# Per-turn scratch output and ordering of the Scalar engine's statistics passes in the gated group-norm kernel

A Trainium2 kernel in raw Bass, reviewed for correctness before it was run.

## The reference

~~~python
import numpy as np
import jax
import jax.numpy as jnp
def _softmax(x, axis=-1):
    return jax.nn.softmax(x, axis=axis)
def _gelu(x):
    return jax.nn.gelu(x, approximate=True)
def _silu(x):
    return jax.nn.silu(x)
def _sigmoid(x):
    return jax.nn.sigmoid(x)
def _layernorm(x, axis=-1, eps=1e-5):
    m = jnp.mean(x, axis=axis, keepdims=True)
    v = jnp.var(x, axis=axis, keepdims=True)
    return (x - m) / jnp.sqrt(v + eps)
def _scatter_add(tgt, idx, src, axis=0):
    return tgt.at[idx].add(src)
def _segment_sum(src, seg, n):
    return jax.ops.segment_sum(src, seg, n)
kernel_name = 'mk_conv_preact_d1_conv_nhwc64_5b561b'
def setup_inputs(seed: int = 0):
    np.random.seed(seed)
    _w = jnp.asarray
    def _rec_inputs():
        import jax
        import jax.numpy as jnp
        _gk = jax.random.key(seed)
        x = -8.268e-05 + 0.9999 * jax.random.normal(jax.random.fold_in(_gk, 1), (16, 224, 224, 64), jnp.float32)
        return x
    x = _rec_inputs()
    def _L0_conv_setup():
        import jax, jax.numpy as jnp
        import numpy as np
        K = 1254
        key = jax.random.key(seed)
        k1, k2 = jax.random.split(key)
        x = jax.random.normal(k1, (16, 224, 224, 64), dtype=jnp.float32)
        gating_kernel = jax.random.normal(k2, (2, 2, 64, 1), dtype=jnp.float32) * 0.05
        return {'x': x, 'gating_kernel': gating_kernel}
    _L0_conv_all = _L0_conv_setup()
    _L0_conv_in = {k: v for k, v in _L0_conv_all.items() if k in ('gating_kernel', )}
    del _L0_conv_all
    return {
        "x": x,
        "L0_conv_gating_kernel": _L0_conv_in["gating_kernel"],
    }
def reference(x, L0_conv_gating_kernel):
    import jax
    import jax.numpy as jnp
    def _L0_conv_ref(x, gating_kernel):
        import jax, jax.numpy as jnp
        import numpy as np
        K = 1254
        B, H, W, C = x.shape
        kh, kw = (gating_kernel.shape[0], gating_kernel.shape[1])
        g = jax.lax.conv_general_dilated(x, gating_kernel, window_strides=(kh, kw), padding='VALID', dimension_numbers=('NHWC', 'HWIO', 'NHWC'))[..., 0]
        Ho, Wo = (g.shape[1], g.shape[2])
        n = Ho * Wo
        flat = g.reshape(B, n)
        values, indices = jax.lax.top_k(flat, K)
        batch_idx = jnp.arange(B)[:, None]
        gate = jnp.zeros((B, n), dtype=x.dtype).at[batch_idx, indices].add(values)
        gate = gate.reshape(B, Ho, Wo)
        gate_full = jnp.broadcast_to(gate[:, :, None, :, None], (B, Ho, kh, Wo, kw)).reshape(B, H, W)
        return x * gate_full[..., None]
    def _gn(v, G=32, eps=1e-5):
        B_, H_, W_, C_ = v.shape
        g = v.reshape(B_, H_, W_, G, C_ // G)
        m = jnp.mean(g, axis=(1, 2, 4), keepdims=True)
        s = jnp.var(g, axis=(1, 2, 4), keepdims=True)
        return ((g - m) / jnp.sqrt(s + eps)).reshape(v.shape)
    def _ln_c(v, eps=1e-6):
        m = jnp.mean(v, axis=-1, keepdims=True)
        s = jnp.var(v, axis=-1, keepdims=True)
        return (v - m) / jnp.sqrt(s + eps)
    def _ln_t(v, eps=1e-5):
        m = jnp.mean(v, axis=-1, keepdims=True)
        s = jnp.var(v, axis=-1, keepdims=True)
        return (v - m) / jnp.sqrt(s + eps)
    def _to_tokens(v):
        B_, H_, W_, C_ = v.shape
        return v.reshape(B_, H_ * W_, C_)
    def _from_tokens(t, like):
        return t.reshape(like.shape)
    x = x + _L0_conv_ref(_gn(x), L0_conv_gating_kernel)
    return x
_drawn_inputs = setup_inputs
def setup_inputs(seed=0):
    import zlib
    import numpy as np
    out = dict(_drawn_inputs(seed))
    spreads = {}
    factors = {}
    for name, (base, spread) in spreads.items():
        noise = np.random.default_rng([zlib.crc32(name.encode()), seed]).standard_normal(out[name].shape)
        drawn = base * np.exp(spread * noise) if base else spread * noise
        out[name] = jnp.asarray(drawn.astype(out[name].dtype))
    for name, factor in factors.items():
        out[name] = (out[name] * factor).astype(out[name].dtype)
    return out
~~~

## The kernel before

This version failed with a data race:

~~~text
RaceCondition: Single-core race (core 0)
WRITE(unused) without proper synchronization with prior op WRITE(unused) which is Activation instruction #1, but this WRITE is only synchronized with Activation instructions through #0.
Prior Instruction I-1037 : ACT Activation wait:S[turn_ready]>=1 out=[dt.bfloat16@unused_set:[[896, 128], [1, 896]], dt.float32@sums_set:[[56, 128], [1, 1]]] in=[dt.float32@turned_set:[[1792, 128], [1, 896]], 0, 1, 0] func=ActivationFunctionType.Identity 
Current Instruction I-1038 : ACT Activation out=[dt.bfloat16@unused_set:[[896, 128], [1, 896]], dt.float32@sums_set+28:[[56, 128], [1, 1]]] in=[dt.float32@turned_set:[[1792, 128], [1, 896]], 0, 1, 0] func=ActivationFunctionType.Square  update:S[turn_done]++1
~~~

~~~python
from contextlib import ExitStack
import numpy as np
import concourse.bass as bass
import concourse.mybir as mybir
F32 = mybir.dt.float32
BF16 = mybir.dt.bfloat16
I32 = mybir.dt.int32
ALU = mybir.AluOpType
ACT = mybir.ActivationFunctionType
AX = mybir.AxisListType
TOP = 1254
GROUPS = 32
EPS = 1e-5
BITS = 32
class Image:
    def __init__(self, half, odd, first=False):
        self.half, self.odd, self.first = half, odd, first
    def count(self, each, plus):
        return self.half * (2 * each) + (each * self.odd + plus)
    def uses(self, each):
        return self.half * each + each
    @property
    def number(self):
        return self.half * 2 + self.odd
    def next(self):
        return Image(self.half + 1, 0) if self.odd else Image(self.half, 1)
def gating_kernel(nc, x, weights, out):
    IMAGES, HEIGHT, WIDTH, CH = x.shape
    P = 128
    PA, PB = 16, 8
    ROWS = HEIGHT // PA
    CHUNKS = ROWS // 2
    BLOCKS = WIDTH // PB // 2
    STRIP = 2 * CH
    ROW = BLOCKS * STRIP
    GATES = CHUNKS * BLOCKS
    SQ = 32
    QUADS = P // SQ
    TURN = ROW // 2
    TURNS = 4
    IMG_TURNS = CHUNKS * TURNS
    PART = BLOCKS * GROUPS
    NORM = HEIGHT * WIDTH * (CH // GROUPS)
    SHARED = 2
    PRIVATE = ROWS - SHARED
    PAD = 32
    assert P == PA * PB and IMAGES % 2 == 0 and PART <= 512
    VECTOR_ORDER = [6, 0, 4]
    VECTOR_LATE = VECTOR_ORDER[-1]
    POOL_CHUNKS = [1, 2, 3, 5]
    TABLE_ORDER = [1, 6, 0, 2, 3, 4, 5]
    STORE_ORDER = [1, 0, 2, 3, 4, 5]
    AT_ONCE = 4
    LATE_TURNS = 4
    ctx = ExitStack()
    with ctx:
        def sb(name, shape, dt=F32):
            return ctx.enter_context(nc.sbuf_tensor(name, shape, dt))
        def psum(name, shape):
            return ctx.enter_context(nc.psum_tensor(name, shape, F32))
        def sem(name):
            return ctx.enter_context(nc.semaphore(name))
        xbuf = sb("xbuf", [P, 2 * PRIVATE + SHARED, ROW])
        parts = sb("parts", [P, GATES, GROUPS])
        turned = sb("turned", [P, 2, TURN])
        unused = sb("unused", [P, TURN], BF16)
        pool_tables = sb("pool_tables", [P, 2, PART])
        spread = sb("spread", [P, 2, BLOCKS, GROUPS])
        identity = sb("identity", [P, P])
        ones = sb("ones", [P, P])
        ones_bf = sb("ones_bf", [P, P], BF16)
        row_before = sb("row_before", [P, PA, PB], BF16)
        band_same = sb("band_same", [P, PA, PB], BF16)
        band_before = sb("band_before", [P, PA, PB], BF16)
        quad_same = sb("quad_same", [P, QUADS, SQ], BF16)
        combine_w = sb("combine_w", [P, QUADS, SQ])
        in_group = sb("in_group", [P, GROUPS // 2])
        group_w = sb("group_w", [P, 2, 2, 2, QUADS, GROUPS])
        diagonal = sb("diagonal", [P, SQ])
        w_col = sb("w_col", [P, 2, 2, 2])
        w_group = sb("w_group", [P, GROUPS])
        gate_pad = sb("gate_pad", [P, 8, PAD])
        gate_t = sb("gate_t", [P, 2 * P])
        sums = sb("sums", [P, 2, 2, ROWS])
        sums2 = sb("sums2", [P, 2, 2])
        own = sb("own", [P, 1])
        group_sums = sb("group_sums", [P, 2, GROUPS])
        stat = sb("stat", [P, 5, GROUPS])
        deviation = sb("deviation", [P, GROUPS])
        shift = sb("shift", [P, 1])
        gates = sb("gates", [P, GATES])
        picked = sb("picked", [P, GATES], BF16)
        equal = sb("equal", [P, GATES], BF16)
        scanned = sb("scanned", [P, GATES], BF16)
        zeros = sb("zeros", [P, GATES], BF16)
        candidate = sb("candidate", [P, 1], I32)
        flip = sb("flip", [P, 1], I32)
        count = sb("count", [P, 1], BF16)
        eq_rows = sb("eq_rows", [P, CHUNKS], BF16)
        eq_cum = sb("eq_cum", [P, CHUNKS], BF16)
        eq_before = sb("eq_before", [P, CHUNKS], BF16)
        room = sb("room", [P, 1])
        limit = sb("limit", [P, CHUNKS])
        combine_ps = [psum(f"combine_ps{i}", [P, 512]) for i in range(2)]
        scale_ps = psum("scale_ps", [P, 512])
        offset_ps = psum("offset_ps", [P, 512])
        parts_ps = [psum(f"parts_ps{i}", [P, 512]) for i in range(2)]
        misc_ps = psum("misc_ps", [P, 512])
        sums_ps = misc_ps[:, 0:2 * GROUPS].rearrange("p (s g) -> p s g", s=2)
        norm_ps = misc_ps[:, 64:64 + 2 * GROUPS].rearrange("p (s g) -> p s g", s=2)
        total_ps = misc_ps[:, 128:129]
        above_ps = misc_ps[:, 129:130]
        before_ps = misc_ps[:, 136:136 + CHUNKS]
        gate_ps = misc_ps[:, 256:512]
        w_loaded = sem("w_loaded")
        settled = sem("settled")
        loaded = [[sem(f"loaded{o}_{c}") for c in range(CHUNKS)] for o in range(2)]
        stored = [[sem(f"stored{o}_{c}") for c in range(CHUNKS)] for o in range(2)]
        const_step = sem("const_step")
        w_ready = sem("w_ready")
        w_summed = sem("w_summed")
        turn_ready = sem("turn_ready")
        turn_done = sem("turn_done")
        part_done = sem("part_done")
        combine_ready = sem("combine_ready")
        combine_done = sem("combine_done")
        combine_read = sem("combine_read")
        parts_copied = sem("parts_copied")
        sums_ready = sem("sums_ready")
        sums_added = sem("sums_added")
        var_ready = sem("var_ready")
        dev_ready = sem("dev_ready")
        step = sem("step")
        combined = sem("combined")
        count_ready = sem("count_ready")
        total_ready = sem("total_ready")
        ties_ready = sem("ties_ready")
        ties_added = sem("ties_added")
        gate_ready = sem("gate_ready")
        gate_turned = sem("gate_turned")
        gate_copied = sem("gate_copied")
        scale_ready = sem("scale_ready")
        offset_ready = sem("offset_ready")
        vec_scaled = sem("vec_scaled")
        vec_applied = sem("vec_applied")
        tables_copied = sem("tables_copied")
        pool_scaled = sem("pool_scaled")
        pool_applied = sem("pool_applied")
        NV, NP = len(VECTOR_ORDER), len(POOL_CHUNKS)
        def slot(odd, row):
            return ROWS + row if odd and row < PRIVATE else row
        def x_row(odd, row):
            return xbuf[:, slot(odd, row), :]
        def rows_of(chunk):
            return [2 * chunk, 2 * chunk + 1]
        DMA_COUNT = 2 * 16
        def dram_row(t, image, row):
            v = t[image.number].rearrange("(a t) (b w) c -> a b t (w c)", a=PA, b=PB)
            return v[:, :, row, :]
        def load(eng, image, chunk, row):
            s = slot(image.odd, row)
            eng.dma_start(xbuf[:, s, :], dram_row(x, image, row))\
               .then_inc(loaded[image.odd][chunk], 16)
        def store(eng, image, chunk, row):
            s = slot(image.odd, row)
            eng.dma_start(dram_row(out, image, row), xbuf[:, s, :])\
               .then_inc(stored[image.odd][chunk], 16)
        def run(phase, turns, eng):
            last = IMAGES // 2 - 1
            first = Image(0, 0, True)
            if turns:
                for k in range(IMG_TURNS):
                    turns(first, k)
            phase(first, None, Image(0, 1))
            with eng.Fori(0, last) as t:
                phase(Image(t, 1), Image(t, 0), Image(t + 1, 0))
                phase(Image(t + 1, 0), Image(t, 1), Image(t + 1, 1))
            phase(Image(last, 1), Image(last, 0), None)
        block = ctx.enter_context(nc.Block())
        @block.sync
        def _(sp):
            with nc.allow_non_contiguous_dma("256 weights, once"):
                for i in range(QUADS):
                    for kh in range(2):
                        sp.dma_start(w_col[i * SQ:(i + 1) * SQ, kh], weights[kh].rearrange(
                            "kw (h u) o -> u kw (h o)", u=SQ)).then_inc(w_loaded, 16)
            def load_chunk(image, chunk, part=None):
                for n, row in enumerate(rows_of(chunk)):
                    if part is None or n == part:
                        load(sp, image, chunk, row)
            def settle():
                sp.sem_inc(settled, 1)
            def store_chunk(image, chunk):
                if chunk in POOL_CHUNKS:
                    sp.wait_ge(pool_applied, image.count(4 * NP, 4 * POOL_CHUNKS.index(chunk) + 4))
                else:
                    sp.wait_ge(vec_applied, image.count(4 * NV, 4 * VECTOR_ORDER.index(chunk) + 4))
                settle()
                for row in rows_of(chunk):
                    store(sp, image, chunk, row)
            def freed(image, chunk):
                sp.wait_ge(stored[image.odd][chunk], image.uses(DMA_COUNT))
                settle()
            def phase(image, load1, load2):
                image1 = image.next()
                image2 = image1.next()
                store_chunk(image, 6)
                if load1:
                    freed(image, 6)
                    load_chunk(image1, 6)
                for c in STORE_ORDER:
                    store_chunk(image, c)
                    if load2:
                        freed(image, c)
                        load_chunk(image2, c)
            first, second = Image(0, 0, True), Image(0, 1)
            for c in range(CHUNKS):
                load_chunk(first, c)
            for c in range(6):
                load_chunk(second, c)
            phase(first, True, True)
            last = IMAGES // 2 - 1
            with sp.Fori(0, last - 1) as t:
                phase(Image(t, 1), True, True)
                phase(Image(t + 1, 0), True, True)
            phase(Image(last - 1, 1), True, True)
            phase(Image(last, 0), True, False)
            phase(Image(last, 1), False, False)
            for odd in range(2):
                for c in range(CHUNKS):
                    freed(Image(last, odd), c)
        CONSTS = 12 + 1 + 4 * 3 + 2 + 8 * 4 + 5 + 1
        @block.gpsimd
        def _(pool):
            n = 0
            def done(ins):
                nonlocal n
                n += 1
                ins.then_inc(const_step, 1)
                pool.wait_ge(const_step, n)
            for t, v in ((identity, 0.0), (ones, 1.0), (ones_bf, 1.0), (row_before, 1.0), (band_same, 1.0),
                         (band_before, 1.0), (in_group, 1.0), (diagonal, 0.0), (gate_pad, 0.0), (zeros, 0.0),
                         (quad_same, 1.0), (group_w, 1.0)):
                done(nc.gpsimd.memset(t[:], v))
            def keep(t, base, step_q, pattern):
                done(nc.gpsimd.affine_select(out=t, in_=t, compare_op=ALU.is_ge, fill=0.0, base=base,
                                             pattern=pattern, channel_multiplier=step_q))
            def one_at_zero(t, base, pattern):
                done(nc.gpsimd.affine_select(out=t, in_=t, compare_op=ALU.not_equal, fill=1.0, base=base,
                                             pattern=pattern, channel_multiplier=1))
            one_at_zero(identity[:, :], 0, [[-1, P]])
            for j in range(0, P, 32):
                one_at_zero(diagonal[j:j + 32, :], 0, [[-1, SQ]])
                keep(in_group[j:j + 32, :], 0, 1, [[-2, GROUPS // 2]])
                keep(in_group[j:j + 32, :], 1, -1, [[2, GROUPS // 2]])
            keep(quad_same[:], 0, 1, [[-SQ, QUADS], [0, SQ]])
            keep(quad_same[:], SQ - 1, -1, [[SQ, QUADS], [0, SQ]])
            for kh in (0, 1):
                for kw in (0, 1):
                    for h in (0, 1):
                        w = group_w[:, kh, kw, h]
                        keep(w, 0, 1, [[-SQ, QUADS], [0, GROUPS]])
                        keep(w, SQ - 1, -1, [[SQ, QUADS], [0, GROUPS]])
                        keep(w, SQ * h, 1, [[-SQ, QUADS], [-2, GROUPS]])
                        keep(w, 1 - SQ * h, -1, [[SQ, QUADS], [2, GROUPS]])
            keep(band_same[:], 0, 1, [[-PB, PA], [0, PB]])
            keep(band_same[:], PB - 1, -1, [[PB, PA], [0, PB]])
            keep(row_before[:], 0, 1, [[-PB, PA], [0, PB]])
            keep(row_before[:], -1, -1, [[PB, PA], [1, PB]])
            keep(band_before[:], -1, -1, [[PB, PA], [0, PB]])
            done(nc.gpsimd.memset(gate_pad[:, :, BLOCKS:BLOCKS + 1], 1.0))
            def views(odd, chunk):
                for row in (0, 1):
                    r = x_row(odd, 2 * chunk + row).rearrange("p (n w g t) -> p w n g t", n=BLOCKS, w=2, t=2)
                    for w in (0, 1):
                        yield r[:, w]
            def table(j):
                return pool_tables[:, j, :].rearrange("p (n g) -> p n g", g=GROUPS).unsqueeze(3)\
                    .to_broadcast([P, BLOCKS, GROUPS, 2])
            def phase(image, chunks):
                for k in chunks:
                    pool.wait_ge(tables_copied, image.count(2 * NP, 2 * k + 1))
                    for v in views(image.odd, POOL_CHUNKS[k]):
                        nc.gpsimd.tensor_tensor(v, v, table(0), ALU.mult).then_inc(pool_scaled, 1)
                    pool.wait_ge(tables_copied, image.count(2 * NP, 2 * k + 2))
                    for j, v in enumerate(views(image.odd, POOL_CHUNKS[k])):
                        pool.wait_ge(pool_scaled, image.count(4 * NP, 4 * k + j + 1))
                        nc.gpsimd.tensor_tensor(v, v, table(1), ALU.add).then_inc(pool_applied, 1)
            assert n == CONSTS, n
            with pool.Fori(0, IMAGES // 2) as t:
                phase(Image(t, 0), range(NP))
                phase(Image(t, 1), range(NP))
        @block.scalar
        def _(act):
            def turn(image, k):
                y, row, h = turned[:, k % 2, :], k // 2, k % 2
                act.wait_ge(turn_ready, image.count(IMG_TURNS, k + 1))
                nc.scalar.activation(unused[:, :], y, ACT.Identity, accum_out=sums[:, 0, h, row:row + 1])
                nc.scalar.activation(unused[:, :], y, ACT.Square,
                                     accum_out=sums[:, 1, h, row:row + 1]).then_inc(turn_done, 1)
                if k % TURNS == 1 and k > 1:
                    copy_parts(image, k // TURNS - 1)
                if k == IMG_TURNS - 1:
                    copy_parts(image, CHUNKS - 1)
            def copy_parts(image, c):
                act.wait_ge(part_done, image.count(IMG_TURNS, TURNS * (c + 1)))
                if c == 0 and not image.first:
                    act.wait_ge(combined, image.count(1, 0))
                nc.scalar.activation(parts[:, c * BLOCKS:(c + 1) * BLOCKS, :],
                                     parts_ps[(c + image.odd * CHUNKS) % 2][:, 0:PART]
                                     .rearrange("p (n g) -> p n g", g=GROUPS),
                                     ACT.Identity).then_inc(parts_copied, 1)
            def pool_tables_copy(image, k):
                n = TABLE_ORDER.index(POOL_CHUNKS[k])
                if k or not image.first:
                    act.wait_ge(pool_applied, image.count(4 * NP, 4 * k))
                for ready, ps, j in ((scale_ready, scale_ps, 0), (offset_ready, offset_ps, 1)):
                    act.wait_ge(ready, image.count(CHUNKS, n + 1))
                    nc.scalar.activation(pool_tables[:, j, :], ps[:, 0:PART], ACT.Identity)\
                      .then_inc(tables_copied, 1)
            def phase(image, before, after):
                act.wait_ge(var_ready, image.count(1, 1))
                nc.scalar.activation(deviation[:, :], stat[:, 2, :], ACT.Sqrt).then_inc(dev_ready, 1)
                if before:
                    pool_tables_copy(before, 2)
                if after:
                    for k in range(8):
                        turn(after, k)
                if before:
                    pool_tables_copy(before, 3)
                if after:
                    for k in range(8, IMG_TURNS - LATE_TURNS):
                        turn(after, k)
                pool_tables_copy(image, 0)
                pool_tables_copy(image, 1)
                if after:
                    for k in range(IMG_TURNS - LATE_TURNS, IMG_TURNS):
                        turn(after, k)
            run(phase, turn, act)
            final = Image(IMAGES // 2 - 1, 1)
            pool_tables_copy(final, 2)
            pool_tables_copy(final, 3)
        @block.tensor
        def _(pe):
            pe.wait_ge(const_step, CONSTS)
            pe.wait_ge(w_ready, 1)
            for n in range(8):
                w = group_w[:, n // 4, n // 2 % 2, n % 2].rearrange("p i g -> p (i g)")
                mm = nc.tensor.matmul(misc_ps[:, 0:P], ones[:, :], w, start=n == 0, stop=n == 7)
            mm.then_inc(w_summed, 1)
            def turn(image, k):
                chunk, row, h = k // TURNS, k // 2 % 2, k % 2
                if k % TURNS == 0 and (chunk >= 2 or not image.first):
                    pe.wait_ge(parts_copied, image.count(CHUNKS, chunk - 1))
                pe.wait_ge(turn_ready, image.count(IMG_TURNS, k + 1))
                y = turned[:, k % 2, :].rearrange("p (n w v) -> p w n v", w=2, v=SQ)
                for kw in (0, 1):
                    mm = nc.tensor.matmul(parts_ps[(chunk + image.odd * CHUNKS) % 2][:, 0:PART],
                                          group_w[:, row, kw, h].rearrange("p i g -> p (i g)"), y[:, kw],
                                          start=(k % TURNS == 0 and kw == 0), stop=(k % TURNS == TURNS - 1 and kw == 1))
                mm.then_inc(part_done, 1)
            def tables(image, n):
                chunk = TABLE_ORDER[n]
                q, half = chunk % 4, chunk // 4
                for ready, ps, j in ((scale_ready, scale_ps, 0), (offset_ready, offset_ps, 1)):
                    if n or not image.first:
                        prev = TABLE_ORDER[n - 1]
                        if prev in POOL_CHUNKS:
                            pe.wait_ge(tables_copied, image.count(2 * NP, 2 * POOL_CHUNKS.index(prev) + j + 1 - (0 if n else 2 * NP)))
                        else:
                            pe.wait_ge(vec_scaled if j == 0 else vec_applied,
                                       image.count(4 * NV, 4 * VECTOR_ORDER.index(prev) + 4))
                    nc.tensor.matmul(ps[:, 0:PART], gate_t[q * 32:q * 32 + BLOCKS + 1, half * P:(half + 1) * P],
                                     spread[q * 32:q * 32 + BLOCKS + 1, j, :, :].rearrange("p n g -> p (n g)"),
                                     start=True, stop=True).then_inc(ready, 1)
            def phase(image, before, after):
                pe.wait_ge(sums_ready, image.count(1, 1))
                nc.tensor.matmul(misc_ps[:, 0:2 * GROUPS], ones[:, :], group_sums[:, :, :].rearrange("p s g -> p (s g)"),
                                 start=True, stop=True).then_inc(sums_added, 1)
                pe.wait_ge(combine_ready, image.count(1, 1))
                pe.wait_ge(parts_copied, image.count(CHUNKS, CHUNKS))
                for c in range(CHUNKS):
                    if c >= 2:
                        pe.wait_ge(combine_read, image.count(CHUNKS, c - 1))
                    nc.tensor.matmul(combine_ps[c % 2][:, 0:PART], combine_w[:].rearrange("p i q -> p (i q)"),
                                     parts[:, c * BLOCKS:(c + 1) * BLOCKS, :].rearrange("p n v -> p (n v)"),
                                     start=True, stop=True).then_inc(combine_done, 1)
                if before:
                    tables(before, AT_ONCE)
                    tables(before, AT_ONCE + 1)
                for r in range(BITS):
                    pe.wait_ge(count_ready, image.count(BITS, r + 1))
                    nc.tensor.matmul(total_ps, ones_bf[:, :], count[:, :], start=True, stop=True)\
                      .then_inc(total_ready, 1)
                    if after and r > 8:
                        turn(after, r - 9)
                    if before and r == 16:
                        tables(before, AT_ONCE + 2)
                if after:
                    turn(after, BITS - 9)
                pe.wait_ge(ties_ready, image.count(1, 1))
                nc.tensor.matmul(above_ps, ones_bf[:, :], count[:, :], start=True, stop=True)
                flat = "q a b -> q (a b)"
                nc.tensor.matmul(before_ps, row_before[:].rearrange(flat), eq_rows[:, :], start=True, stop=False)
                nc.tensor.matmul(before_ps, band_same[:].rearrange(flat), eq_before[:, :], start=False, stop=False)
                nc.tensor.matmul(before_ps, band_before[:].rearrange(flat),
                                 eq_cum[:, CHUNKS - 1:CHUNKS].to_broadcast([P, CHUNKS]), start=False, stop=True)\
                  .then_inc(ties_added, 1)
                pe.wait_ge(gate_ready, image.count(1, 1))
                for h in (0, 1):
                    mm = nc.tensor.transpose(gate_ps[:, h * P:(h + 1) * P],
                                             gate_pad[:, 4 * h:4 * h + 4, :].rearrange("p k n -> p (k n)"), identity[:, :])
                mm.then_inc(gate_turned, 1)
                pe.wait_ge(gate_copied, image.count(1, 1))
                for n in range(AT_ONCE):
                    tables(image, n)
                if after:
                    for k in range(IMG_TURNS - LATE_TURNS, IMG_TURNS):
                        turn(after, k)
            run(phase, turn, pe)
            for n in range(AT_ONCE, CHUNKS):
                tables(Image(IMAGES // 2 - 1, 1), n)
        @block.vector
        def _(dve):
            dve.wait_ge(w_loaded, 2 * QUADS * 16)
            dve.wait_ge(const_step, CONSTS)
            for kh in (0, 1):
                for kw in (0, 1):
                    for h in (0, 1):
                        w = group_w[:, kh, kw, h]
                        ins = nc.vector.tensor_scalar(w, w, w_col[:, kh, kw, h:h + 1], None, ALU.mult)
            ins.then_inc(w_ready, 1)
            dve.wait_ge(w_summed, 1)
            nc.vector.tensor_copy(w_group[:, :], misc_ps[:, 0:GROUPS])
            def turn(image, k):
                chunk, row, h = k // TURNS, k // 2, k % 2
                if k % TURNS == 0:
                    dve.wait_ge(loaded[image.odd][chunk], image.uses(DMA_COUNT))
                if k >= 2 or not image.first:
                    dve.wait_ge(turn_done, image.count(IMG_TURNS, k - 1))
                    dve.wait_ge(part_done, image.count(IMG_TURNS, k - 1))
                src = x_row(image.odd, row).rearrange("p (m h u) -> p h m u", h=2, u=SQ)[:, h]
                dst = turned[:, k % 2, :].rearrange("p (m v) -> p m v", v=SQ)
                nc.vector.transpose(dst, src).then_inc(turn_ready, 1)
            def bulk(image, n):
                chunk = VECTOR_ORDER[n]
                views = []
                for row in (0, 1):
                    r = x_row(image.odd, 2 * chunk + row).rearrange("p (n w g t) -> p w n g t", n=BLOCKS, w=2, t=2)
                    views += [r[:, 0], r[:, 1]]
                def table(ps):
                    return ps[:, 0:PART].rearrange("p (n g) -> p n g", g=GROUPS).unsqueeze(3)\
                        .to_broadcast([P, BLOCKS, GROUPS, 2])
                k = TABLE_ORDER.index(chunk)
                for j, v in enumerate(views):
                    if j == 0:
                        dve.wait_ge(scale_ready, image.count(CHUNKS, k + 1))
                    nc.vector.tensor_tensor(v, v, table(scale_ps), ALU.mult).then_inc(vec_scaled, 1)
                    yield
                for j, v in enumerate(views):
                    if j == 0:
                        dve.wait_ge(offset_ready, image.count(CHUNKS, k + 1))
                    dve.wait_ge(vec_scaled, image.count(4 * NV, 4 * n + j + 1))
                    nc.vector.tensor_tensor(v, v, table(offset_ps), ALU.add).then_inc(vec_applied, 1)
                    yield
            def phase(image, before, after):
                steps = 0
                def chain(ins):
                    nonlocal steps
                    steps += 1
                    ins.then_inc(step, 1)
                    dve.wait_ge(step, image.count(STEPS, steps))
                def rows(t):
                    return t[:, :].rearrange("p (k n) -> p k n", n=BLOCKS)
                dve.wait_ge(turn_done, image.count(IMG_TURNS, IMG_TURNS))
                chain(nc.vector.tensor_reduce(sums2[:], sums[:], AX.X, ALU.add))
                nc.vector.tensor_tensor(group_sums[:, :, :].rearrange("p s (h g) -> p s h g", h=2),
                                        in_group[:, :].unsqueeze(1).unsqueeze(1).to_broadcast([P, 2, 2, GROUPS // 2]),
                                        sums2[:].unsqueeze(3).to_broadcast([P, 2, 2, GROUPS // 2]), ALU.mult)\
                  .then_inc(sums_ready, 1)
                dve.wait_ge(sums_added, image.count(1, 1))
                chain(nc.vector.tensor_scalar(stat[:, 0:2, :], sums_ps, 1.0 / NORM, None, ALU.mult))
                chain(nc.vector.tensor_tensor(stat[:, 3, :], stat[:, 0, :], stat[:, 0, :], ALU.mult))
                chain(nc.vector.tensor_tensor(stat[:, 4, :], stat[:, 1, :], stat[:, 3, :], ALU.subtract))
                nc.vector.tensor_scalar(stat[:, 2, :], stat[:, 4, :], 0.0, EPS, ALU.max, ALU.add).then_inc(var_ready, 1)
                dve.wait_ge(dev_ready, image.count(1, 1))
                chain(nc.vector.reciprocal(stat[:, 1, :], deviation[:, :]))
                chain(nc.vector.tensor_tensor(stat[:, 3, :], stat[:, 1, :], stat[:, 1, :], ALU.mult))
                chain(nc.vector.tensor_tensor(stat[:, 4, :], stat[:, 3, :], stat[:, 2, :], ALU.mult))
                chain(nc.vector.tensor_scalar(stat[:, 4, :], stat[:, 4, :], -0.5, 1.5, ALU.mult, ALU.add))
                nc.vector.tensor_tensor(norm_ps[:, 0, :], stat[:, 1, :], stat[:, 4, :], ALU.mult)
                chain(nc.vector.tensor_tensor(stat[:, 1, :], stat[:, 1, :], stat[:, 4, :], ALU.mult))
                chain(nc.vector.scalar_tensor_tensor(stat[:, 4, :], stat[:, 1, :], 1.0, diagonal[:, :], ALU.mult,
                                                     ALU.mult, accum_out=own[:, :]))
                nc.vector.tensor_scalar(combine_w[:], quad_same[:], own[:, 0:1], None, ALU.mult)\
                  .then_inc(combine_ready, 1)
                chain(nc.vector.scalar_tensor_tensor(stat[:, 3, :], stat[:, 0, :], -1.0, stat[:, 1, :], ALU.mult, ALU.mult))
                nc.vector.tensor_copy(norm_ps[:, 1, :], stat[:, 3, :])
                chain(nc.vector.scalar_tensor_tensor(stat[:, 4, :], stat[:, 3, :], 1.0, w_group[:, :], ALU.mult,
                                                     ALU.mult, accum_out=shift[:, :]))
                for c in range(CHUNKS):
                    dve.wait_ge(combine_done, image.count(CHUNKS, c + 1))
                    nc.vector.transpose(parts[:, c * BLOCKS:(c + 1) * BLOCKS, :],
                                        combine_ps[c % 2][:, 0:PART].rearrange("p (n v) -> p n v", v=SQ))\
                      .then_inc(combine_read, 1)
                dve.wait_ge(combine_read, image.count(CHUNKS, CHUNKS))
                nc.vector.tensor_scalar(gates[:, :], parts[:, :, 0], shift[:, 0:1], None, ALU.add).then_inc(combined, 1)
                dve.wait_ge(combined, image.count(1, 1))
                chain(nc.vector.memset(candidate[:, :], 0))
                late = bulk(before, NV - 1) if before else iter(())
                for r in range(BITS):
                    nc.vector.tensor_scalar(picked[:, :], gates[:, :], candidate[:, 0:1].bitcast(F32), None, ALU.is_ge,
                                            ALU.add, accum_out=count[:, :]).then_inc(count_ready, 1)
                    if r < 8:
                        next(late, None)
                    elif after:
                        turn(after, r - 8)
                    dve.wait_ge(total_ready, image.count(BITS, r + 1))
                    chain(nc.vector.tensor_scalar(flip[:, :], total_ps, float(TOP), float(2 ** (31 - r)) if r else -1.0,
                                                  ALU.is_lt, ALU.mult))
                    next_bit = 2 ** (30 - r) if r < BITS - 1 else 0
                    chain(nc.vector.scalar_tensor_tensor(candidate[:, :], candidate[:, :], next_bit, flip[:, :],
                                                         ALU.bitwise_xor, ALU.bitwise_xor))
                kth = candidate[:, 0:1].bitcast(F32)
                nc.vector.tensor_scalar(picked[:, :], gates[:, :], kth, None, ALU.is_gt, ALU.add, accum_out=count[:, :])
                chain(nc.vector.tensor_scalar(equal[:, :], gates[:, :], kth, None, ALU.is_equal))
                with nc.allow_low_precision("counts up to BLOCKS are exact in bfloat16"):
                    chain(nc.vector.tensor_reduce(eq_rows[:, :], rows(equal), AX.X, ALU.add))
                chain(nc.vector.tensor_tensor_scan(eq_cum[:, :], eq_rows[:, :], zeros[:, 0:CHUNKS], 0.0, ALU.add, ALU.add))
                nc.vector.tensor_tensor(eq_before[:, :], eq_cum[:, :], eq_rows[:, :], ALU.subtract).then_inc(ties_ready, 1)
                nc.vector.tensor_tensor_scan(scanned[:, :], equal[:, :], zeros[:, :], 0.0, ALU.add, ALU.add)
                dve.wait_ge(ties_added, image.count(1, 1))
                chain(nc.vector.tensor_scalar(room[:, :], above_ps, -1.0, float(TOP), ALU.mult, ALU.add))
                chain(nc.vector.tensor_tensor(limit[:, :], before_ps, eq_before[:, :], ALU.subtract))
                chain(nc.vector.tensor_scalar(limit[:, :], limit[:, :], -1.0, room[:, 0:1], ALU.mult, ALU.add))
                chain(nc.vector.tensor_tensor(rows(scanned), rows(scanned),
                                              limit[:, :].unsqueeze(2).to_broadcast([P, CHUNKS, BLOCKS]), ALU.is_le))
                chain(nc.vector.tensor_tensor(equal[:, :], equal[:, :], scanned[:, :], ALU.mult))
                chain(nc.vector.tensor_tensor(picked[:, :], picked[:, :], equal[:, :], ALU.add))
                if before:
                    dve.wait_ge(offset_ready, image.count(CHUNKS, 0))
                d = diagonal[:, 0:BLOCKS].unsqueeze(2).to_broadcast([P, BLOCKS, GROUPS])
                for j in (0, 1):
                    ins = nc.vector.tensor_tensor(spread[:, j, :, :], d, norm_ps[:, j:j + 1, :].to_broadcast([P, BLOCKS, GROUPS]),
                                                  ALU.mult)
                chain(ins)
                chain(nc.vector.tensor_scalar(spread[:, 0, :, :], spread[:, 0, :, :], diagonal[:, BLOCKS:BLOCKS + 1], None, ALU.add))
                nc.vector.tensor_tensor(gate_pad[:, 0:CHUNKS, 0:BLOCKS], rows(gates), rows(picked), ALU.mult)\
                  .then_inc(gate_ready, 1)
                dve.wait_ge(gate_turned, image.count(1, 1))
                nc.vector.tensor_copy(gate_t[:, :], gate_ps).then_inc(gate_copied, 1)
                for n in range(NV - 1):
                    for _ in bulk(image, n):
                        pass
                if after:
                    for k in range(IMG_TURNS - LATE_TURNS, IMG_TURNS):
                        turn(after, k)
                assert steps == STEPS, steps
            STEPS = 24 + 2 * BITS
            run(phase, turn, dve)
            for _ in bulk(Image(IMAGES // 2 - 1, 1), NV - 1):
                pass
def kernel(**inputs):
    import concourse.bacc as bacc
    from concourse.bass_utils import run_bass_kernel_spmd
    nc = bacc.Bacc("TRN2", target_bir_lowering=False, num_devices=1,
                    dynamic_dma_scratch_size=1024)
    arrays, args = {}, []
    for name in ("x", "L0_conv_gating_kernel"):
        a = np.ascontiguousarray(inputs[name])
        arrays[name] = a
        args.append(nc.dram_tensor(name, a.shape, mybir.dt.from_np(a.dtype), kind="ExternalInput").ap())
    args.append(nc.dram_tensor("out", arrays["x"].shape, F32, kind="ExternalOutput").ap())
    gating_kernel(nc, *args)
    return run_bass_kernel_spmd(nc, [arrays], core_ids=[0]).results[0]["out"]
~~~

## The change

The Scalar engine makes two passes over each transposed half-row, Identity for the sum and Square for the sum of squares, and only the accumulator outputs matter. The change gives each pass its own half of the discarded output buffer `unused`. It also makes each turn wait for the previous turn's `turn_done`, so that successive writes to either half are ordered. The rest of the pipeline is unchanged.

~~~diff
--- before.py
+++ after.py
@@ -62,9 +62,9 @@
             return ctx.enter_context(nc.semaphore(name))
         xbuf = sb("xbuf", [P, 2 * PRIVATE + SHARED, ROW])
         parts = sb("parts", [P, GATES, GROUPS])
         turned = sb("turned", [P, 2, TURN])
-        unused = sb("unused", [P, TURN], BF16)
+        unused = sb("unused", [P, 2, TURN], BF16)
         pool_tables = sb("pool_tables", [P, 2, PART])
         spread = sb("spread", [P, 2, BLOCKS, GROUPS])
         identity = sb("identity", [P, P])
         ones = sb("ones", [P, P])
@@ -294,10 +294,12 @@
         def _(act):
             def turn(image, k):
                 y, row, h = turned[:, k % 2, :], k // 2, k % 2
                 act.wait_ge(turn_ready, image.count(IMG_TURNS, k + 1))
-                nc.scalar.activation(unused[:, :], y, ACT.Identity, accum_out=sums[:, 0, h, row:row + 1])
-                nc.scalar.activation(unused[:, :], y, ACT.Square,
+                if k or not image.first:
+                    act.wait_ge(turn_done, image.count(IMG_TURNS, k))
+                nc.scalar.activation(unused[:, 0, :], y, ACT.Identity, accum_out=sums[:, 0, h, row:row + 1])
+                nc.scalar.activation(unused[:, 1, :], y, ACT.Square,
                                      accum_out=sums[:, 1, h, row:row + 1]).then_inc(turn_done, 1)
                 if k % TURNS == 1 and k > 1:
                     copy_parts(image, k // TURNS - 1)
                 if k == IMG_TURNS - 1:
~~~

## The check

The check is the build for the chip, then a run in the instruction-level simulator with its race detector on. The run must end, and the outputs must be finite and agree with the reference within bounds. The ways it can end:

A. it passes
B. a data race: two accesses to the same memory (SBUF, PSUM or DRAM) that nothing orders, a PSUM bank conflict among them
C. a semaphore race: a wait that different increments can meet, or an increment or clear that is not ordered with a wait and can change what the wait sees
D. deadlock or hang: instructions wait on each other for ever, whether the build finds the cycle, the simulator stops, or the run times out
E. NaN or inf turns up in an output or on the way
F. wrong values: finite, but they differ from the reference by more than the check allows
G. a read of memory that was never written or still holds another tile's data, or an access out of bounds
H. the build refuses the kernel: no space, an operand or instruction that the hardware rules do not allow, or a check of the builder such as low-precision accumulation
I. the chip stops the program with an error

## The review, before the run

**The reported race.** In one turn, Identity now writes `unused[:, 0, :]` and Square writes `unused[:, 1, :]`, so the two no longer overlap. Across turns, Identity of turn k follows `act.wait_ge(turn_done, image.count(IMG_TURNS, k))`. Square of turn k-1 makes that increment. The earlier race report measures order as "synchronized with Activation instructions through #n", so waiting on Square also covers the Identity before it. The accumulator columns differ in `sums[:, 0, ...]` and `sums[:, 1, ...]`. The write pair is closed.

**Counts.** `count(28, k)` is 56·half + 28·odd + k, which is exactly the number of Squares the Scalar engine has already issued. Turn 0 of the first image is skipped by `if k or not image.first`. Turn 0 of image 1 waits for 28, and the final value is 448. The engine waits only on its own earlier work, so no cycle is added.

**Neighbours checked and found safe.**
- `turned`: the Vector engine overwrites a slot only after `turn_done` and `part_done` reach `count(IMG_TURNS, k - 1)`, which is the last use of that slot.
- `parts_ps`: chunk c waits for `parts_copied` at `count(CHUNKS, chunk - 1)`, which covers chunk c-2 in the same bank. Seven chunks per image is odd, and the bank index includes `image.odd * CHUNKS`.
- `parts`: `copy_parts` for chunk 0 waits for the previous image's `combined`.
- `sums`: the chained `tensor_reduce` into `sums2` ends before the next image's first `turn_ready`.
- Shapes: `unused[:, 0, :]` is [128, 896] bf16, the same shape as `y`.
- Numerics: the stored bf16 values are never read, and the accumulators are fp32 as before.

**Space in SBUF.** This is the place that deserves the least trust. Every `sb(...)` tensor is entered on one `ExitStack`, so all are live together. ROW is 1792, TURN 896, GATES 98 and PART 448. Bytes per partition:
- `xbuf`: 26·1792·4 = 186368.
- `parts`: 12544.
- `turned`: 7168.
- `unused`: 2·896·2 = 3584, up from 1792.
- `pool_tables` and `spread`: 3584 each.
- Subtotal: 216832.
- `identity` and `ones`: 1024.
- The five 128-wide bf16 constants: 1280.
- `combine_w`: 512.
- `in_group`: 64.
- `group_w`: 4096.
- `diagonal`, `w_col` and `w_group`: 288.
- `gate_pad` and `gate_t`: 2048.
- Subtotal: 226144.
- `sums` through `shift`: 1272.
- `gates`: 392.
- The four 98-wide bf16 tensors: 784.
- The last small tensors, `candidate` to `limit`: 84.
- Total: 228676.

The Trainium skill's SBUF page gives 224 KiB of active memory per partition on trn2, which is 229376 bytes, less the DMA-descriptor scratch. The kernel sets that scratch with `dynamic_dma_scratch_size=1024`. If this is bytes per partition, as the page's 16 KiB figure is, 228352 bytes remain.

The old total was 226884, which left 1468 bytes. The change adds 1792, so the new total is over by 324 bytes before any padding. Rounding each tensor up to 32 bytes would add about 380 more. On these numbers the old version fits and the new one does not, so allocation would fail before simulation.

The remaining doubt is how the builder charges the scratch. Without it, the unpadded total would fit under 229376 with 700 bytes to spare, and even the padded total of about 229056 would fit.

**If it does fit.** The earlier run stopped at the second Scalar instruction, so the later orderings have not been shown clean by that run. A further race is the next most likely failure.

Chances: A 14%, B 9%, C 1%, D 2%, E 0.5%, F 2%, G 1%, H 70%, I 0.5%.

Forecast: H

## The result

The version was refused by the build.

~~~text
AssertionError: ran out of SBUF while allocating tensor equal (dt.bfloat16[128, 98]); need 196B, have 92B (base=229252, top=229344)
  line 576, in kernel: gating_kernel(nc, *args)
  line 93, in gating_kernel: equal = sb("equal", [P, GATES], BF16)
  line 58, in sb: return ctx.enter_context(nc.sbuf_tensor(name, shape, dt))
~~~

## The repair

A later version passed the same check. Against the failing version:

~~~diff
--- before.py
+++ after.py
@@ -63,7 +63,7 @@
         xbuf = sb("xbuf", [P, 2 * PRIVATE + SHARED, ROW])
         parts = sb("parts", [P, GATES, GROUPS])
         turned = sb("turned", [P, 2, TURN])
-        unused = sb("unused", [P, 2, TURN], BF16)
+        unused = sb("unused", [P, TURN], BF16)
         pool_tables = sb("pool_tables", [P, 2, PART])
         spread = sb("spread", [P, 2, BLOCKS, GROUPS])
         identity = sb("identity", [P, P])
@@ -121,6 +121,7 @@
         w_summed = sem("w_summed")
         turn_ready = sem("turn_ready")
         turn_done = sem("turn_done")
+        turn_summed = sem("turn_summed")
         part_done = sem("part_done")
         combine_ready = sem("combine_ready")
         combine_done = sem("combine_done")
@@ -297,8 +298,10 @@
                 act.wait_ge(turn_ready, image.count(IMG_TURNS, k + 1))
                 if k or not image.first:
                     act.wait_ge(turn_done, image.count(IMG_TURNS, k))
-                nc.scalar.activation(unused[:, 0, :], y, ACT.Identity, accum_out=sums[:, 0, h, row:row + 1])
-                nc.scalar.activation(unused[:, 1, :], y, ACT.Square,
+                nc.scalar.activation(unused[:, :], y, ACT.Identity,
+                                     accum_out=sums[:, 0, h, row:row + 1]).then_inc(turn_summed, 1)
+                act.wait_ge(turn_summed, image.count(IMG_TURNS, k + 1))
+                nc.scalar.activation(unused[:, :], y, ACT.Square,
                                      accum_out=sums[:, 1, h, row:row + 1]).then_inc(turn_done, 1)
                 if k % TURNS == 1 and k > 1:
                     copy_parts(image, k // TURNS - 1)
~~~

## Which parts matter

Each of these was run through the same check:

- only the part of the repair at lines 66 to 66 (from `unused = sb("unused", [P, 2, TURN], BF16)`) of the failing version: was refused by the build ("IndexError: too many indices for AP: access pattern is 2-dimensional, but 3 were indexed /   line 293, in gating_kernel: @block.scalar /   line 341, in _: run(phase, turn, act)")
- only the part of the repair at lines 124 to 124 (from `part_done = sem("part_done")`) of the failing version: was refused by the build, as before
- the repair without its part at lines 66 to 66 (from `unused = sb("unused", [P, 2, TURN], BF16)`) of the failing version: was refused by the build, as before
- the repair without its part at lines 300 to 301 (from `nc.scalar.activation(unused[:, 0, :], y, ACT.Identity, accum_out=sums[`) of the failing version: was refused by the build ("IndexError: too many indices for AP: access pattern is 2-dimensional, but 3 were indexed /   line 294, in gating_kernel: @block.scalar /   line 342, in _: run(phase, turn, act)")

## Why

**The fault.** The line `unused = sb("unused", [P, 2, TURN], BF16)` doubles a discarded buffer. TURN is 896, so it grows from 1792 to 3584 bytes per partition. Every `sb(...)` tensor is entered on one `ExitStack`, so none is freed before the last is placed. The kernel had less spare room than that.

**The arithmetic.** The failing tensor is `equal`, far below `unused` in the list. Added up unpadded, in code order:

- `xbuf` 186368, `parts` 12544, `turned` 7168, `unused` 3584, `pool_tables` 3584, `spread` 3584: 216832.
- `identity` through `gate_t`: 9312 more, giving 226144.
- `sums` through `shift`: 1272, giving 227416.
- `gates` 392 and `picked` 196, giving 228004.

The tool puts the next free byte at `base=229252`, which is 1248 above that sum. The value of `dynamic_dma_scratch_size=1024` would explain 1024 of the 1248. The other 224 are not explained by anything shown. The ceiling is `top=229344`, 32 bytes below 224 KiB. That leaves 92 bytes, and `equal` needs 98·2 = 196.

`equal` is only where the list ran out. From `equal` through `limit` another 672 bytes are needed, unpadded. With at least the same 1248 the whole set ends at 229924 or later, at least 580 past the top. Without the added 1792 it ends below the top. That agrees with the earlier version, which was built and reached the race detector. The constant 1248 is an inference.

**The repair.** Returning `unused` to `[P, TURN]` gives the 1792 bytes back, and this cures the fault rather than hiding it. The runs of parts decide it: the repair without that line "was refused by the build, as before". The line alone was refused with "IndexError: too many indices for AP", because the two activations still index `unused[:, 0, :]` and `unused[:, 1, :]`. The repair without the edit to the activations gave the same IndexError. The declaration and its two uses must change together.

**What does not concern space.** The semaphore `turn_summed`, its increment and its wait free nothing, and its declaration alone left the build refused as before. They are there because sharing one buffer again brings Identity and Square of a turn back onto the same bytes. That is the race the original version was stopped for. The new wait for `image.count(IMG_TURNS, k + 1)` is met by the Identity of turn k itself, so Square starts only after it.

The wait on `turn_done` was already in the failing version and stays. It orders the Identity of turn k after the Square of turn k-1. The repair without it, and the shared buffer with only that wait, were not run.

**Not settled.** No run shows whether the two-half buffer would have been free of races, because the build stopped before the simulator. Nor is it shown whether lowering the DMA scratch, or shrinking another tensor, would have let it build (not run).

## On a chip

The build refused the kernel, so nothing would reach a chip. The limit behind the refusal is mostly real: the Trainium skill's SBUF page gives 224 KiB of active memory per partition on trn2 with an unbacked address hole above it, and the inferred end, 229924 or later, lies at least 548 bytes past that. The tensors alone, 228676 bytes, would fit, so the bytes set aside by the builder decide the matter.

## The review in hindsight

The review was right, and the deciding step was to add up every `sb(...)` tensor per partition. It did not judge the change by its race ordering alone. It found 228676 against an old total of 226884, and saw that the added 1792 bytes exceeded the room left.

Its ceiling was not exact. It took "228352 bytes remain", that is, 229376 less the 1024 of scratch, and predicted an overrun of 324 bytes. The tool's `base` and `top` imply 1280 bytes beyond the tensors' own sizes by then, and an overrun of at least 580. The extra 256 bytes could not be read from the code, and they only widened the margin.

The reported base alone does not settle its doubt about 32-byte padding.

"The write pair is closed" was never tested, because the build stopped first.

## What to carry to other kernels

When a race is cured by giving each writer its own buffer, add up all live SBUF tensors per partition again, and include what the builder reserves. The tensor named in an out-of-space message is the one at which the list ran out, so look for the one that grew. Where memory is nearly full, a semaphore between two writers of one scratch buffer can do the work of a second buffer. After a change of a tensor's rank, check every line that indexes it.
